# A change to a kernel

A Trainium2 kernel in raw Bass. Each change is traced through the code before it is run; then its result is given, and at the end why.

## The inputs

From the reference program:

~~~python
kernel_name = 'mk_audio_tower_d2_tok_audfeat512_r4_ba1c73'
~~~

The reference program's inputs, by name, type and shape:

~~~text
x: float32 [32, 750, 64]
L0_tok_W: float32 [1024, 128]
L0_tok_b: float32 [128]
L0_tok_gamma: float32 [128]
L0_tok_beta: float32 [128]
L0_attn_A_log: float32 [128, 16]
L0_attn_ln_gamma: float32 [128]
L0_attn_ln_beta: float32 [128]
L0_attn_delta_W: float32 [128, 1]
L0_attn_delta_b: float32 [1]
L0_attn_B_W: float32 [128, 2048]
L0_attn_B_b: float32 [2048]
L0_attn_C_W: float32 [128, 2048]
L0_attn_C_b: float32 [2048]
L0_attn_D_W: float32 [128, 128]
L0_attn_D_b: float32 [128]
L0_attn_D_scale: float32 [128]
L0_attn_key_W: float32 [128, 64]
L0_attn_key_b: float32 [64]
L0_attn_recall_W: float32 [64, 128]
L0_attn_recall_b: float32 [128]
L0_attn_gate_W: float32 [128, 1]
L0_attn_gate_b: float32 [1]
L0_attn_M: float32 [64, 64]
L0_ffn_w_gating: float32 [128, 6]
L0_ffn_gamma: float32 [128]
L0_ffn_w1: float32 [6, 128, 512]
L0_ffn_w2: float32 [6, 512, 128]
L1_attn_qkv_w: float32 [384, 128]
L1_attn_qkv_b: float32 [384]
L1_attn_rpb: float32 [16, 13]
L1_attn_proj_w: float32 [128, 128]
L1_attn_proj_b: float32 [128]
L1_ffn_router_w: float32 [11, 128]
L1_ffn_W1: float32 [6, 128, 341]
L1_ffn_b1: float32 [6, 341]
L1_ffn_W2: float32 [6, 341, 128]
L1_ffn_b2: float32 [6, 128]
~~~

## The kernel

This version passes the check below. Parts that the changes do not touch are left out, as marked.

~~~python
import math
from contextlib import ExitStack
import concourse.bass as bass
from concourse import mybir
def audio_tower(nc, t, out):
    f32 = mybir.dt.float32
    f32r = mybir.dt.float32r
    ALU = mybir.AluOpType
    ACT = mybir.ActivationFunctionType
    AX = mybir.AxisListType.X
    B, L, D = out.shape
    CB = 4
    NCH = B // CB
    NP = NCH // 2
    CT = CB * L
    TOK = B * L
    G = L + 1
    NS = 16
    NE = 6
    HID = 512
    HT = HID // D
    FF = 341
    FT = 3
    FR = FF - 2 * D
    K = 7
    HEADS = 16
    OH = K * HEADS
    NPART = 11
# ... lines 29 to 33 left out
    SCALE = float(D // HEADS) ** -0.5
# ... lines 35 to 45 left out
    with ctx:
        def sb(name, shape, dt=f32):
            return ctx.enter_context(nc.sbuf_tensor("s_" + name, shape, dt))
        def sem(name):
            return ctx.enter_context(nc.semaphore(name))
# ... lines 51 to 83 left out
        psum = ctx.enter_context(nc.psum_tensor("psum", [128, 8, 512], f32))
# ... lines 85 to 93 left out
        def take(*shape, parts=128):
            n = 1
            for s in shape:
                n *= s
            view = R[0:parts, taken[0]:taken[0] + n]
            taken[0] += n
            assert taken[0] <= R_COLS
            if len(shape) > 1:
                ax = "abcd"[:len(shape)]
                view = view.rearrange("p (" + " ".join(ax) + ") -> p " + " ".join(ax),
                                      **{x: s for x, s in zip(ax, shape)})
            return view
        def bank(b, parts=128, n=CT):
            return psum[0:parts, b, 0:n]
        def bank_tm(b):
            return psum[0:L, b, 0:CB * D].rearrange("p (j d) -> p j d", j=CB)
# ... lines 110 to 122 left out
        class Tally:
# ... lines 124 to 128 left out
            def wait(self, apart=False):
                (wait_apart(self.eng, self.sem, self.base + self.n) if apart
                 else self.eng.wait_ge(self.sem, self.base + self.n))
            def loop(self, trips, per):
                start = self.base + self.n
                with self.eng.Fori(0, trips) as i:
                    self.base, self.n = start + i * per, 0
                    yield i
# ... lines 137 to 141 left out
        def fm(tile, c):
            return tile[:, bass.ds(c * CT, CT)]
# ... lines 144 to 156 left out
        def norm_stats(dve, nm, step, src, u, two=False):
# ... lines 158 to 200 left out
        def norm_transposes(pe, nm, u, c, banks):
            for w in range(nm.n):
# ... lines 203 to 208 left out
                for j in range(CB):
                    ins = pe.transpose(psum[:, b, j * L:(j + 1) * L], (xs1 if w else xs)[:, u, j, :], ident[0:L, 0:L])
                ins.then_inc(nm.xT_ready, 1)
        def norm_copies(act, nm, u, c, banks, scale=None, bias=None, dst=xfm, hi=None):
            for w in range(nm.n):
                wait_apart(act, nm.xT_ready, 2 * nm.n + nm.n * c + w + 1)
                b = banks[w if nm.n == 2 else u]
                if w == 0:
                    if nm.n == 1 and hi is not None:
                        act.activation(fm(hi, c), bank(b), ACT.Copy)
                    ins = act.activation(dst[:, u] if dst is lgx else fm(dst, c), bank(b), ACT.Copy)
                else:
                    act.activation(fm(hi, c), bank(b), ACT.Identity, scale=scale, bias=bias)
                    ins = act.activation(fm(xnfm, c), bank(b), ACT.Identity, scale=scale, bias=bias)
# ... lines 223 to 226 left out
        y_fm = take(2, CT)
# ... lines 228 to 250 left out
        split_hi = sb("split_hi", [128, NE * FF], f32r)
        split_lo = sb("split_lo", [128, NE * FF], f32r)
# ... lines 253 to 272 left out
        sig = take(2, CT)
        cF = take(2, CT)
        lgx = take(2, CT)
# ... lines 276 to 298 left out
        before = take(L, parts=L)
# ... lines 300 to 318 left out
        rt_const, token_ready, ones_ready = sem("rt_const"), sem("token_ready"), sem("ones_ready")
        cnt_mm, cum_ready, cnt_read = sem("cnt_mm"), sem("cum_ready"), sem("cnt_read")
        tile_ready, slot_ready, id_ready = sem("tile_ready"), sem("slot_ready"), sem("id_ready")
        w1 = take(NE, HID)
        w2 = take(NE, HT, D)
        XN = take(B, XD, parts=L)
        xt = take(2, XD)
        xeT = take(2, TS)
        ot = take(2, D)
        w12_ready = sem("w12_ready")
        scat_done = sem("scat_done")
        xt_ready = [sem("xt_ready0"), sem("xt_ready1")]
        xT_mm = sem("xT_mm")
        xeT_ready = sem("xeT_ready")
        h_mm = sem("h_mm")
        hid_ready = sem("hid_ready")
        hT_mm = sem("hT_mm")
        hidT_ready = sem("hidT_ready")
        o_mm = sem("o_mm")
        ot_ready = sem("ot_ready")
        ot_stored = [sem("ot_stored0"), sem("ot_stored1")]
        og_ready = [sem("og_ready0"), sem("og_ready1")]
        d_end = taken[0]
        fresh()
        hid = take(2, HID)
        hidT = take(2, HT, TS)
# ... lines 345 to 356 stand in the diff
        v1 = take(NE, FF)
        v2 = take(NE, 2, D)
        v2b = take(NE, D, parts=FR)
        b1b = take(NE, parts=FR)
        b2T = take(NE)
        pwT = take(NE, NPART, parts=CB)
        diag = take(NE, CB, parts=CB)
        ones4 = take(D, parts=CB)
        assert d_end <= W_AT and taken[0] == W_AT + W_COLS
        fresh()
        qkv = take(2, 3, CT)
        prod = take(K, CT)
        S_fm = take(CT, parts=OH)
        P_tm = take(2, CB, OH, parts=L)
        P_fm = take(2, CT, parts=OH)
        pv = take(2, CT)
        pv_t = take(2, CT)
        mx = take(2, CB, HEADS, parts=L)
        sm = take(2, CB, HEADS, parts=L)
        qb = take(1)
        nE = Norm("e", 1)
        wE_ready, qb_ready = sem("wE_ready"), sem("qb_ready")
        qkv_mm, qkv_ready = sem("qkv_mm"), sem("qkv_ready")
        prod_r, S_mm, S_ready = sem("at_prod"), sem("S_mm"), sem("S_ready")
        ST_ready, sub_done, exp_done, P_ready = sem("ST_ready"), sem("sub_done"), sem("exp_done"), sem("P_ready")
        PT_ready, P_fm_ready = sem("PT_ready"), sem("P_fm_ready")
        pb_mm, pb_free = sem("pb_mm"), sem("pb_free")
        proj_mm = sem("proj_mm")
        fh = take(3, FT, CT)
        facc = take(CT)
        ftmp = take(2, CT)
# ... lines 388 to 391 left out
        euler = take(NPART, parts=CB)
        bias_added = sem("bias_added")
        ewp = take(NE, NPART, parts=CB)
# ... lines 395 to 420 left out
        def _(sp):
# ... lines 422 to 432 left out
            sp.dma_start(smallw[:, 0:NE + NPART], t["smallw"]).then_inc(wload, 16)
# ... lines 434 to 456 left out
            for dst, name in ((w_qkv, "w_qkv"), (w_proj, "w_proj"), (sel, "sel"), (spread, "spread"),
                              (rpb_w, "rpb_w"), (posc, "posc")):
# ... lines 459 to 473 left out
            for c in range(NCH):
                if c >= 2:
                    sp.wait_ge(og_ready[c % 2], 16 * (c // 2))
                sp.dma_start(seqs(OG, c), y_rows[c * CT:(c + 1) * CT].rearrange("(b l) d -> l b d", l=L))\
# ... lines 478 to 486 left out
        def _(pool):
# ... lines 488 to 555 left out
                pool.indirect_dma_start(y_rows, bass.IndirectOffsetOnAxis(ap=ids[:, n:n + 1], axis=0),
                                        ot[:, n % 2], None).then_inc(ot_stored[n % 2], 16)
            for u in range(2):
                pool.wait_ge(ot_stored[u], 16 * (NTILE // 2))
            stage_end(pool, 4)
            def rstd_e(c, u):
                wait_apart(pool, nE.var_ready, c + 1)
                norm_pool(pool, nE, step, u, c, nE.rstd_ready, False)
            def add_experts(f, lo, hi, first_wait=None):
                for layer, e, j in FFN[lo:hi]:
                    if (layer, j) == (2, FT - 1):
                        if e == 0 and first_wait is not None:
                            wait_apart(pool, fT_ready, first_wait)
                        wait_apart(pool, fo_free, f * NE + e + 3)
                        if e:
                            wait_apart(pool, facc_add, f * NE + e + 2)
                        a3, t3 = (x.rearrange("p (j l) -> p j l", j=CB) for x in (facc, ftmp[:, e % 2]))
                        other = bb.rearrange("p (j o) -> p j o", o=1).to_broadcast([D, CB, L]) if e == 0 else a3
                        pool.tensor_tensor(a3, t3, other, ALU.add).then_inc(facc_add, 1)
            step.add(pool.memset(euler, math.e))
            step.wait(True)
            def pool_chunk(c, u, att=True, ffn=True, out=True, nxt=True):
                f = c - 1
                if ffn:
                    pool.wait_ge(rt_max, f + 1)
                    pool.tensor_tensor(z[:, 1, 0:NPART], euler, z[:, 0, 0:NPART], ALU.pow).then_inc(rt_exp, 1)
                if att:
# ... lines 583 to 590 stand in the diff
                    for o in range(1, K):
                        wait_apart(pool, pb_free, c * K + o + 1)
# ... lines 593 to 598 stand in the diff
                    norm_pool(pool, nF, step, u, c, nF.rstd_ready, False)
                if ffn:
                    add_experts(f, 27 if att else 17, NF)
            rstd_e(0, 0)
            pool_chunk(0, 0, ffn=False, out=False)
            pool_chunk(1, 1, out=False)
            for c in range(2, NCH - 1):
                pool_chunk(c, c % 2)
            pool_chunk(NCH - 1, 1, nxt=False)
            pool_chunk(NCH, 0, att=False)
            stage_end(pool, 5)
        @block.scalar
        def _(act):
            act.wait_ge(cols_ready, 16)
            act.activation(A_pos[:, :], cols[:, at["A_log"]:at["A_log"] + NS], ACT.Exp).then_inc(prep_act, 1)
            act.sem_inc(y_fm_ready, 2)
            act.sem_inc(nA.xT_free, 2)
            def load_table(func, k):
                act.activation(unused[:, k:k + 1], ident[:, 0:1], func)
            def bias_copy(i):
                for u in range(2):
                    act.wait_ge(y_mm, i * 2 + u + 3)
                    act.wait_ge(yT_ready, i * 2 + u + 1)
                    act.activation(y_fm[:, u], bank(u), ACT.Identity, bias=col("tok_b"), scale=1.0)\
                        .then_inc(y_fm_ready, 1)
            def norms_fm(i):
# ... lines 625 to 659 left out
            def group(tile, u, h):
                return tile[:, u, h * HB * CT:(h + 1) * HB * CT].rearrange("p (s n) -> p s n", s=HB)
# ... lines 662 to 664 left out
            def silus(i, first=False):
                for u in range(2):
                    n = i * 2 + u
                    act.wait_ge(B_free, n + 1)
                    for h in range(NH):
                        wait_apart(act, bc_mm, n * 2 * NH + h + 1)
                        act.activation(group(bufB, u, h), psum[:, h * HB:(h + 1) * HB, 0:CT], ACT.Silu,
# ... lines 672 to 675 left out
                    for h in range(NH):
                        wait_apart(act, bc_mm, n * 2 * NH + NH + h + 1)
                        act.activation(group(bufC, u, h), psum[:, h * HB:(h + 1) * HB, 0:CT], ACT.Silu,
# ... lines 679 to 692 left out
            def gates(i):
                for u in range(2):
                    act.wait_ge(hm_mm, i * 2 + u + 1)
                    act.wait_ge(hm_free, i * 2 + u + 1)
                    act.activation(sig[:, u], bank(2 + u), ACT.Sigmoid, bias=col("gate_b"), scale=1.0)\
# ... lines 698 to 718 left out
            def gelu(t, u):
                act.wait_ge(hT_mm, t + 1)
                act.wait_ge(h_mm, t + 3)
                act.activation(hid[:, u], psum[:, 2 + u, 0:HID], ACT.Gelu).then_inc(hid_ready, 1)
            def rows_out(t, u, stored=None):
# ... lines 724 to 726 left out
                act.activation(ot[:, u], psum[:, 6 + u, 0:D], ACT.Copy).then_inc(ot_ready, 1)
# ... lines 728 to 740 left out
            act.mul(qb, col("qkv_b"), SCALE).then_inc(qb_ready, 1)
            act.wait_ge(qb_ready, 1)
            norm_copies(act, nE, 0, 0, (7, 7))
            act.sem_inc(nF.xT_free, 2)
            act.sem_inc(f_free, 2)
            def gelus(f, lo, hi):
                for layer, e, j in FFN[lo:hi]:
                    if layer == 1:
                        kk = D if j < 2 else FR
                        if j == 0:
                            act.wait_ge(fo_mm, f * NE + e + 1)
                        wait_apart(act, f_mm, (f * NE + e) * FT + j + 1)
                        act.activation(fh[0:kk, e % 3, j], bank(j % 2 if e % 2 == 0 else (j + 1) % 2, kk), ACT.Gelu,
                                       bias=col("b1", 2 * e + j) if j < 2 else b1b[:, e:e + 1], scale=1.0)\
                            .then_inc(f_free, 1)
            def act_chunk(c, u, att=True, ffn=True, nxt=True):
                f = c - 1
                if att:
                    for k, b in enumerate((6, 7, 3)):
                        act.wait_ge(qkv_mm, c * 3 + k + 1)
                        act.activation(qkv[:, u, k], bank(b), ACT.Identity,
                                       bias=qb if k == 0 else col("qkv_b", k),
                                       scale=SCALE if k == 0 else 1.0).then_inc(qkv_ready, 1)
                if ffn:
                    gelus(f, 0, 9)
                else:
# ... lines 767 to 773 stand in the diff
                    act.activation(P_tm[:, u], P_tm[:, u], ACT.Exp).then_inc(exp_done, 1)
                    if ffn:
                        load_table(ACT.Gelu, 1)
                if ffn:
                    gelus(f, 9, 17)
                if att:
                    act.wait_ge(PT_ready, c + 1)
                    act.activation(P_fm[:, u], bank(3, OH), ACT.Copy).then_inc(P_fm_ready, 1)
                if ffn:
                    gelus(f, 17, NF)
                if att and nxt:
                    norm_copies(act, nE, 1 - u, c + 1, (7, 7))
                if att:
                    norm_copies(act, nF, u, c, (5, 5), dst=xnfm, hi=xn_hi)
            act_chunk(0, 0, ffn=False)
            act_chunk(1, 1)
            for c in range(2, NCH - 1):
                act_chunk(c, c % 2)
            act_chunk(NCH - 1, 1, nxt=False)
            act_chunk(NCH, 0, att=False)
            stage_end(act, 5)
        @block.vector
        def _(dve):
            step = Tally(dve, dve_step)
            dve.wait_ge(wload, N_PREP)
            dve.wait_ge(cols_ready, 16)
            step.add(dve.tensor_tensor(w_D[:, :], wprep[:, 0, :], rows[:, 3, :], ALU.mult))
# ... lines 801 to 814 left out
            dve.tensor_copy(MR[:, :], psum[0:64, 7, 0:D]).then_inc(prep_cp, 1)
            dve.wait_ge(prep_mm, 2)
            step.add(dve.tensor_copy(w_mem[:, :], psum[:, 7, 0:D]))
            dve.tensor_tensor(mem_b[:, :], psum[:, 7, D:D + 1], col("recall_b"), ALU.add).then_inc(prep_read, 1)
# ... lines 819 to 849 left out
            def delta_arg(i):
                for u in range(2):
                    c = i * 2 + u
                    dve.wait_ge(delta_mm, c + 1)
                    dve.tensor_scalar(dl[:, bass.ds(c * CT + 1, CT)], bank(6 + u), col("delta_b"), 0.0, ALU.add, ALU.min)\
# ... lines 855 to 938 left out
            for h in range(NH):
                dve.wait_ge(skip_mm, h + 1)
                y3 = Y[:, h * HB * CT:(h + 1) * HB * CT].rearrange("p (s n) -> p s n", s=HB)
                dve.scalar_tensor_tensor(y3, psum[:, h * HB:(h + 1) * HB, 0:CT], skip_b[:, 0:1], y3, ALU.add, ALU.add)
# ... lines 943 to 946 left out
            def memory_read(i):
                for u in range(2):
# ... lines 949 to 951 left out
                    step.add(dve.scalar_tensor_tensor(cF[:, u], bank(u), mem_b[:, 0:1], sig[:, u], ALU.add, ALU.mult))
# ... lines 953 to 975 left out
            def choose(i):
# ... lines 977 to 980 left out
                step.add(dve.tensor_copy(lg8.rearrange("p (u j) e -> p u (j e)", u=2),
                                         psum[0:L, 6:8, LG0:LG0 + CB * NE]))
# ... lines 983 to 994 left out
            def place(i):
# ... lines 996 to 998 left out
                dve.tensor_tensor(rank, cum8, by_expert(psum[0:L, 0, LG0:LG0 + NE]), ALU.add).then_inc(cnt_read, 1)
# ... lines 1000 to 1035 left out
            tt(over, psum[0:1, 0, LG0:LG0 + NE].rearrange("p (e o) -> p e o", o=1).to_broadcast([1, NE, NTHR]),
# ... lines 1037 to 1065 left out
            tt(r3, r3, r1, ALU.add)
            step.add(dve.tensor_scalar(r3, r3, 1e-9, None, ALU.add))
            step.wait()
            step.add(dve.reciprocal(r3, r3))
            step.wait()
            tt(gate[:, :], r1, r3, ALU.mult)
            stage_end(dve, 3)
            dve.sem_inc(id_ready, 2)
            def tile_in(t, u):
                dve.wait_ge(xT_mm, t + 3)
                dve.tensor_copy(ids[:, bass.ds(t, 1)], xt[:, u, D:D + 1]).then_inc(id_ready, 1)
                dve.wait_ge(h_mm, t + 1)
                dve.tensor_scalar(xeT[:, u], psum[:, u, 0:TS], col("ffn_gamma"), None, ALU.mult).then_inc(xeT_ready, 1)
            def hidden_copy(t, u):
                dve.wait_ge(o_mm, t + 1)
                dve.wait_ge(hT_mm, t + 3)
                dve.tensor_copy(hidT[:, u].rearrange("p j t -> p (j t)"), psum[:, 4 + u, 0:HID]).then_inc(hidT_ready, 1)
            tile_in(0, 0)
            tile_in(1, 1)
            with dve.Fori(1, NTILE // 2) as i:
                for u in range(2):
                    tile_in(i * 2 + u, u)
                    hidden_copy(i * 2 + u - 2, u)
            hidden_copy(NTILE - 2, 0)
            hidden_copy(NTILE - 1, 1)
            stage_end(dve, 4)
            def first_experts(c, u):
# ... lines 1093 to 1101 stand in the diff
                norm_apply(dve, nE, u, c)
            dve.sem_inc(fo_free, 2)
            dve.sem_inc(facc_add, 2)
            for u in range(2):
                dve.sem_inc(out_done[u], 16)
            E0, E1 = K // 2, L - K // 2
            def per_head(x):
                return x.rearrange("p j (h o) -> p j h o", o=1).to_broadcast([L, CB, HEADS, K])
            def windowed(u, o, other, k, op_out):
                q3 = other.rearrange("p (j l) -> p j l", j=CB)
                k3 = qkv[:, u, k].rearrange("p (j l) -> p j l", j=CB)
                o3 = op_out.rearrange("p (j l) -> p j l", j=CB)
                yield o3[:, :, E0:E1], q3[:, :, E0:E1], k3[:, :, o:o + E1 - E0]
                for lo, at_k in ((0, o), (E1, L - K + o)):
                    yield (o3[:, :, lo:lo + E0], q3[:, :, lo:lo + E0],
                           k3[:, :, at_k:at_k + 1].to_broadcast([128, CB, E0]))
            N = slice(0, NPART)
            zz = [z[:, k, N] for k in range(8)]
            s1 = [zs[:, k:k + 1] for k in range(8)]
            def ts(o, a, x, y, p, q=None):
                if q is None:
                    step.add(dve.tensor_scalar(o, a, x, None, p))
                else:
                    step.add(dve.tensor_scalar(o, a, x, y, p, q))
                step.wait()
            def red(o, a, op):
# ... lines 1128 to 1135 left out
            def weigh_experts(f, lo, hi):
                for layer, e, j in FFN[lo:hi]:
                    if (layer, j) == (2, FT - 1):
# ... lines 1139 to 1141 left out
                        dve.tensor_tensor(ftmp[:, e % 2].rearrange("p (j l) -> p j l", j=CB),
                                          bank((2, 4)[e % 2]).rearrange("p (j l) -> p j l", j=CB), w, ALU.mult)\
                            .then_inc(fo_free, 1)
            def store_chunk(g, u, turn):
                dve.wait_ge(fT_ready, g + 1)
                dve.wait_ge(out_done[u], 16 * (turn + 1))
                dve.tensor_tensor(fo[:, u], bank_tm(6), seqs(H, g), ALU.add).then_inc(out_ready, 1)
            def dve_chunk(c, u, turn, att=True, ffn=True, out=True, nxt=True):
                f = c - 1
                if ffn:
                    dve.wait_ge(lgt_mm, f + 1)
                    ts(zz[0], psum[0:CB, 5, 448:448 + NPART], 1.0 / L, None, ALU.mult)
                    red(s1[0], zz[0], ALU.max)
                    dve.tensor_scalar(zz[0], zz[0], s1[0], None, ALU.subtract).then_inc(rt_max, 1)
                if att:
                    dve.wait_ge(qkv_ready, c * 3 + 3)
                    q3, k3 = (qkv[:, u, k].rearrange("p (j l) -> p j l", j=CB) for k in (0, 1))
                    p4 = prod.rearrange("p o (j l) -> p o j l", j=CB)
                    for lo, w0 in ((0, 0), (E1, L - K)):
                        dve.tensor_tensor(
                            p4[:, :, :, lo:lo + E0],
                            q3[:, :, lo:lo + E0].rearrange("p (o j) l -> p o j l", o=1).to_broadcast([D, K, CB, E0]),
                            k3[:, :, w0:w0 + K].rearrange("p j (o l) -> p o j l", l=1).to_broadcast([D, K, CB, E0]),
                            ALU.mult)
                    for o in range(K):
                        dve.tensor_tensor(p4[:, o, :, E0:E1], q3[:, :, E0:E1], k3[:, :, o:o + E1 - E0], ALU.mult)\
                            .then_inc(prod_r, 1)
                if not ffn:
                    dve.wait_ge(v1_hi_ready, 1)
                    dve.tensor_tensor(v1_lo[:, :, :], v1, v1_hi[:, :, :].bitcast(f32), ALU.subtract).then_inc(v1_split, 1)
                if ffn:
                    dve.wait_ge(rt_exp, f + 1)
                    red(s1[1], zz[1], ALU.add)
                    step.add(dve.reciprocal(s1[1], s1[1]))
                    step.wait()
                    ts(zz[1], zz[1], s1[1], None, ALU.mult)
                    first_largest(zz[1], s1[2], zz[2])
                    step.add(dve.scalar_tensor_tensor(zz[3], zz[2], -2.0, zz[1], ALU.mult, ALU.add))
                    step.wait()
                    first_largest(zz[3], s1[3], zz[4])
                    step.add(dve.tensor_tensor(zz[2], zz[2], zz[4], ALU.add))
                    tt(s1[4], s1[2], s1[3], ALU.add)
                    step.add(dve.reciprocal(s1[4], s1[4]))
                    step.wait()
                    step.add(dve.scalar_tensor_tensor(zz[5], zz[2], s1[4], zz[1], ALU.mult, ALU.mult))
                    step.wait()
                    if f == 0:
                        dve.wait_ge(wF_ready, 8 * 16)
                    tt(ewp, pwT, zz[5].rearrange("p (o k) -> p o k", o=1).to_broadcast([CB, NE, NPART]), ALU.mult)
                    red(ewr, ewp, ALU.add)
                    step.add(dve.scalar_tensor_tensor(ewr, ewr, 1e-6, ewr, ALU.is_gt, ALU.mult))
# ... lines 1193 to 1202 stand in the diff
                    dve.wait_ge(ST_ready, c + 1)
# ... lines 1204 to 1209 stand in the diff
                    step.wait()
                    step.add(dve.reciprocal(sm[:, u], sm[:, u]))
                    step.wait()
                    dve.tensor_tensor(p4, p4, per_head(sm[:, u]), ALU.mult).then_inc(P_ready, 1)
                if ffn:
                    dve.wait_ge(ew_mm, f + 1)
                    step.add(dve.tensor_copy(ew, psum[:, 5, 464:464 + NE * CB].rearrange("p (e b) -> p e b", e=NE)))
                    step.wait()
                    step.add(dve.tensor_tensor(ewb, ew, b2T.rearrange("p (e o) -> p e o", o=1).to_broadcast([D, NE, CB]),
                                               ALU.mult))
                    step.wait()
                    dve.tensor_reduce(bb, ewb.rearrange("p e b -> p b e"), AX, ALU.add).then_inc(ew_ready, 1)
# ... lines 1222 to 1227 stand in the diff
                            dve.wait_ge(pv_add, c * (K - 1) + o - 2)
                        dst_t = pv[:, u] if o == 0 else pv_t[:, o % 2]
                        for dst, a, b in windowed(u, o, bank(6 + o % 2), 2, dst_t):
                            ins = dve.tensor_tensor(dst, a, b, ALU.mult)
# ... lines 1232 to 1237 stand in the diff
                    dve.wait_ge(bias_added, c + 1)
                    step.add(dve.tensor_tensor(seqs(H, c), bank_tm(3), seqs(H, c), ALU.add))
                    step.wait(True)
                    norm_stats(dve, nF, step, seqs(H, c), u)
                    if nxt:
                        normed_e(c + 1, 1 - u)
                    dve.wait_ge(nF.rstd_ready, c + 1)
                    norm_apply(dve, nF, u, c)
                if ffn:
                    weigh_experts(f, 27 if att else 17, NF)
                if att:
                    dve.wait_ge(nF.xT_free, c + 3)
                    dve.tensor_tensor(fm(xn_lo, c), fm(xnfm, c), fm(xn_hi, c).bitcast(f32), ALU.subtract)\
# ... lines 1251 to 1257 stand in the diff
            for c in range(2, NCH - 1):
                dve_chunk(c, c % 2, c // 2)
            dve_chunk(NCH - 1, 1, NP - 1, nxt=False)
            dve_chunk(NCH, 0, NP, att=False)
            store_chunk(NCH - 1, 1, NP - 1)
            stage_end(dve, 5)
        @block.tensor
        def _(pe):
            pe.sem_inc(y_mm, 2)
            pe.sem_inc(yT_ready, 2)
            pe.sem_inc(nA.xT_ready, 4)
            pe.sem_inc(yT_free, 2)
            def embed(i):
                for u in range(2):
                    c = i * 2 + u
                    pe.wait_ge(xg_ready[u], 16 * (i + 1))
                    pe.wait_ge(y_fm_ready, c + 1)
                    x4 = xg[:, u].rearrange("p j (b g) -> p j b g", b=CB)
                    for n in range(8):
                        j, h = n // 2, n % 2
                        ins = pe.matmul(bank(u).rearrange("p (b l) -> p b l", b=CB), w_emb[:, j, h, :],
                                        x4[:, j, :, h:h + L], start=(n == 0), stop=(n == 7))
                    ins.then_inc(y_mm, 1)
            def to_tm(i):
                for u in range(2):
                    c = i * 2 + u
# ... lines 1284 to 1291 left out
            def delta(i):
                for u in range(2):
# ... lines 1294 to 1296 left out
                    pe.matmul(bank(6 + u), wprep[:, 1, :], fm(xnfm, c), start=True, stop=True).then_inc(delta_mm, 1)
# ... lines 1298 to 1302 left out
            pe.matmul(psum[0:64, 7, 0:D], wprep[0:64, 4, 0:64], wprep[0:64, 5, :], start=True, stop=True)\
                .then_inc(prep_mm, 1)
            pe.wait_ge(prep_cp, 1)
            pe.matmul(psum[:, 7, 0:D], wprep[0:64, 3, :], MR[:, :], start=True, stop=True)
            pe.matmul(psum[:, 7, D:D + 1], MR[:, :], keyb[:, :], start=True, stop=True).then_inc(prep_mm, 1)
# ... lines 1308 to 1320 left out
            def states(i, s):
                for u in range(2):
# ... lines 1323 to 1325 left out
                    for k in range(2):
                        for h in range(NH):
                            pe.wait_ge(bc_free, n * 2 * NH + k * NH + h + 1)
                            for c in range(h * HB, (h + 1) * HB):
                                a, b = c * CT, (c + 1) * CT
                                pe.matmul(bank(c), w_hi[:, s, u, k, :], xn_lo[:, a:b], start=True, stop=False)
                                pe.matmul(bank(c), w_lo[:, s, u, k, :], xn_hi[:, a:b], start=False, stop=False)
                                ins = pe.matmul(bank(c), w_hi[:, s, u, k, :], xn_hi[:, a:b], start=False, stop=True)
# ... lines 1334 to 1338 left out
            for c in range(NCH):
                pe.matmul(bank(c), w_D[:, :], xfm[:, c * CT:(c + 1) * CT], start=True, stop=False)
            for u in range(2):
                pe.wait_ge(prod_ready, NS - 1 + u)
                for c in range(NCH):
                    ins = pe.matmul(bank(c), ident[:, :], bufC[:, u, c * CT:(c + 1) * CT], start=False, stop=(u == 1))
# ... lines 1345 to 1349 left out
            def read_memory(i):
                for u in range(2):
                    c = i * 2 + u
                    pe.wait_ge(hm_free, c + 1)
                    pe.matmul(bank(u), w_mem[:, :], fm(Y, c), start=True, stop=True)
                    pe.matmul(bank(2 + u), wprep[:, 2, :], fm(Y, c), start=True, stop=True).then_inc(hm_mm, 1)
# ... lines 1356 to 1363 left out
            def logits(i):
                for u in range(2):
# ... lines 1366 to 1368 left out
                    for j in range(CB):
                        ins = pe.matmul(psum[0:L, 6 + u, LG0 + j * NE:LG0 + (j + 1) * NE],
# ... lines 1371 to 1376 left out
            def counts(i, total=False):
                n = psum[0:L, 0, LG0:LG0 + NE]
# ... lines 1379 to 1405 left out
            def tile_in(t, u):
                pe.wait_ge(xt_ready[u], 8 * (t - u) + 16)
                pe.transpose(psum[:, u, 0:TS], xt[:, u, 0:D], ident[:, :]).then_inc(xT_mm, 1)
# ... lines 1409 to 1416 left out
            def layer1(t, u, e):
                pe.wait_ge(xeT_ready, t + 1)
                pe.wait_ge(hid_ready, t + 1)
                pe.matmul(psum[:, 2 + u, 0:HID], xeT[:, u], w1[:, bass.ds(e, 1), :].rearrange("p a h -> p (a h)"),
                          start=True, stop=True).then_inc(h_mm, 1)
            def turn(t, u):
                pe.wait_ge(hid_ready, t + 3)
                for j in range(HT):
                    ins = pe.transpose(psum[:, 4 + u, j * TS:(j + 1) * TS], hid[:, u, j * D:(j + 1) * D], ident[:, :])
                ins.then_inc(hT_mm, 1)
            def layer2(t, u, e):
                pe.wait_ge(hidT_ready, t + 1)
                pe.wait_ge(ot_ready, t + 1)
                for j in range(HT):
                    ins = pe.matmul(psum[:, 6 + u, 0:D], hidT[:, u, j], w2[:, bass.ds(e, 1), j].rearrange("p a d -> p (a d)"),
# ... lines 1432 to 1436 left out
            def moe_step(t, u, more=True):
# ... lines 1438 to 1441 left out
                turn(t - 1, 1 - u)
# ... lines 1443 to 1451 left out
            turn(0, 0)
# ... lines 1453 to 1457 left out
            turn(NTILE - 1, 1)
# ... lines 1459 to 1466 left out
            def ffn(f, lo, hi):
                for layer, e, j in FFN[lo:hi]:
                    kk = D if j < 2 else FR
                    if layer == 1:
                        if (e, j) == (0, 0):
                            pe.wait_ge(xf_split, f + 1)
                        pe.wait_ge(f_free, (f * NE + e) * FT + j + 1)
                        o = bank(j % 2 if e % 2 == 0 else (j + 1) % 2, kk)
                        w_hi_, w_lo_ = v1_hi[:, e, j * D:j * D + kk], v1_lo[:, e, j * D:j * D + kk]
                        pe.matmul(o, w_hi_, fm(xn_lo, f), start=True, stop=False)
                        pe.matmul(o, w_lo_, fm(xn_hi, f), start=False, stop=False)
                        pe.matmul(o, w_hi_, fm(xn_hi, f), start=False, stop=True).then_inc(f_mm, 1)
                    else:
                        if j == 0:
                            pe.wait_ge(fo_free, f * NE + e + 1)
                            pe.wait_ge(f_free, 2 + (f * NE + e) * FT + FT)
                        w = v2[:, e, j, :] if j < 2 else v2b[:, e, :]
                        ins = pe.matmul(bank((2, 4)[e % 2]), w, fh[0:kk, e % 3, j], start=(j == 0), stop=(j == FT - 1))
                        if j == FT - 1:
                            ins.then_inc(fo_mm, 1)
            def result_tm(g):
                pe.wait_ge(facc_add, g * NE + NE + 2)
                for j in range(CB):
                    ins = pe.transpose(bank_tm(6)[:, j, :], facc[:, j * L:(j + 1) * L], ident[:, :])
                ins.then_inc(fT_ready, 1)
            def pe_chunk(c, u, att=True, ffn_=True, out=True, nxt=True):
                f = c - 1
                if att:
                    pe.wait_ge(nE.xT_free, c + 3)
                    for k, b in enumerate((6, 7, 3)):
                        pe.matmul(bank(b), w_qkv[:, k, :], fm(xfm, c), start=True, stop=True).then_inc(qkv_mm, 1)
                if ffn_:
                    pe.wait_ge(srep_ready, f + 1)
# ... lines 1500 to 1513 stand in the diff
                    wait_apart(pe, wc_ready, f + 1)
                    pe.matmul(psum[:, 5, 464:464 + NE * CB], ones4, ewd.rearrange("p e b -> p (e b)"),
                              start=True, stop=True).then_inc(ew_mm, 1)
                    ffn(f, 9, 11)
                if att:
                    pe.wait_ge(S_ready, c + 1)
                    for j in range(CB):
                        ins = pe.transpose(psum[0:L, 5, j * OH:(j + 1) * OH], S_fm[:, j * L:(j + 1) * L],
                                           ident[0:OH, 0:OH])
                    ins.then_inc(ST_ready, 1)
                if ffn_:
                    ffn(f, 11, 17)
                if att:
                    pe.wait_ge(P_ready, c + 1)
                    for j in range(CB):
                        ins = pe.transpose(psum[0:OH, 3, j * L:(j + 1) * L], P_tm[:, u, j], ident[0:L, 0:L])
                    ins.then_inc(PT_ready, 1)
                if ffn_:
                    ffn(f, 17, 19)
                if att:
                    pe.wait_ge(P_fm_ready, c + 1)
                    for o in range(K):
                        if o >= 2:
                            pe.wait_ge(pb_free, c * K + o - 1)
                        elif o == 0 and out:
                            pe.wait_ge(out_ready, c - 1)
                        pe.matmul(bank(6 + o % 2), spread[:, o, :], P_fm[:, u], start=True, stop=True).then_inc(pb_mm, 1)
                        if ffn_:
                            ffn(f, 19 + o, 20 + o)
                    if ffn_:
                        ffn(f, 26, 28)
                    pe.wait_ge(pv_add, c * (K - 1) + K - 1)
# ... lines 1546 to 1549 left out
                    if ffn_:
                        ffn(f, 28, 34)
                    if nxt:
                        norm_transposes(pe, nE, 1 - u, c + 1, (7, 7))
                    if ffn_:
                        ffn(f, 34, NF)
                    norm_transposes(pe, nF, u, c, (5, 5))
                elif ffn_:
                    ffn(f, 19, NF)
            pe_chunk(0, 0, ffn_=False, out=False)
# ... lines 1560 to 1564 left out
            pe_chunk(NCH - 1, 1, nxt=False)
            pe_chunk(NCH, 0, att=False)
# ... lines 1567 to 1569 left out
def kernel(**inp):
# ... lines 1571 to 1574 left out
    B, S, C = a["x"].shape
    L = (S - 16) // 8 + 1
    G, D, CB, NS, NE, K, HEADS = L + 1, 128, 4, 16, 6, 7, 16
    f = np.float32
    def c_(x):
        return np.ascontiguousarray(x)
    t = {}
    x = a["x"][:, :G * 8].reshape(B // CB, CB, G, 512).transpose(0, 3, 1, 2)
    t["xg"] = c_(x.reshape(B // CB, 4, 128, CB * G).transpose(0, 2, 1, 3))
    w = a["L0_tok_W"].reshape(C, 2, 8, D).transpose(2, 0, 1, 3).reshape(4, 128, 2, D)
    t["w_emb"] = c_(w.transpose(1, 0, 2, 3))
    one = lambda k: a[k].reshape(D, 1)
    b1 = a["L1_ffn_b1"]
    t["cols"] = c_(np.concatenate([
        one("L0_tok_b"), one("L0_attn_ln_gamma"), one("L0_attn_ln_beta"), one("L0_attn_D_b"),
        one("L0_attn_D_scale"), one("L0_attn_recall_b"), one("L0_ffn_gamma"),
        a["L1_attn_qkv_b"].reshape(3, D).T, a["L0_attn_A_log"], a["L0_attn_B_b"].reshape(D, NS),
        a["L0_attn_C_b"].reshape(D, NS), b1[:, :2 * D].reshape(NE * 2, D).T,
        np.broadcast_to(a["L0_attn_delta_b"].reshape(1, 1), (D, 1)),
        np.broadcast_to(a["L0_attn_gate_b"].reshape(1, 1), (D, 1))], axis=1))
    t["rows"] = c_(np.broadcast_to(np.stack([a["L0_tok_gamma"], a["L0_tok_beta"], a["L1_attn_proj_b"],
                                             a["L0_attn_D_scale"]])[None], (128, 4, D)))
    t["ident"] = np.eye(128, dtype=f)
    t["w_full"] = c_(np.stack([a["L0_attn_D_W"], np.broadcast_to(a["L0_attn_delta_W"], (D, D)),
                               np.broadcast_to(a["L0_attn_gate_W"], (D, D))], axis=1))
    t["key_WT"] = c_(a["L0_attn_key_W"].T)
    t["M_T"] = c_(a["L0_attn_M"].T)
    t["recall_W"] = a["L0_attn_recall_W"]
    t["key_b"] = a["L0_attn_key_b"].reshape(64, 1)
    t["smallw"] = c_(np.concatenate([a["L0_ffn_w_gating"], a["L1_ffn_router_w"].T], axis=1))
    t["prio"] = c_(np.broadcast_to(np.arange(16, 0, -1).astype(f)[None], (128, 16)))
# ... lines 1606 to 1611 left out
    XROWS = NE // 2 * RX + spare * 128
    t["x_init"] = np.zeros((XROWS, D + 4), f)
    t["x_init"][:, D] = TOK + np.arange(XROWS)
    empty = NE // 2 * RX + 128 * np.maximum(np.arange(NTILE) - TOK // 128, 0)
    t["token"] = np.zeros((L, B, 4), f)
    t["token"][:, :, 0] = np.arange(B)[None] * L + np.arange(L)[:, None]
    s = np.where(np.arange(NE) % 2 == 0, 1, -1)
    low = np.arange(NE) // 2 * RX
    first_n = np.where(s > 0, low - 1, -(low + RX)).astype(f)
    t["before"] = np.triu(np.ones((L, L), f), 1)
    t["first_n"] = np.zeros((L, NE), f)
    t["first_n"][0] = first_n
    t["sign"] = c_(np.broadcast_to(s.astype(f)[None], (L, NE)))
    t["thr"] = (first_n[:, None] + 128 * np.arange(NTHR)[None]).astype(f)[None]
    t["tile_no"] = np.arange(NTILE).astype(f)[None]
    t["tile_at"] = (np.where(s > 0, low, low + RX - 128)[None] - empty[:, None]
                    + 128 * s[None] * np.arange(NTILE)[:, None]).astype(f)[None]
    t["tile_rest"] = empty.astype(f)[None]
    rest = np.ones((L, NE, 8), f)
    rest[:, :, 0] = 0
    t["rest"] = rest
    bw = a["L0_attn_B_W"].reshape(D, D, NS).transpose(2, 0, 1)
    cw = a["L0_attn_C_W"].reshape(D, D, NS).transpose(2, 0, 1)
    t["wBC"] = c_(np.stack([bw, cw], axis=2).reshape(NS // 2, 2, D, 2, D).transpose(0, 2, 1, 3, 4))
    t["w1"] = c_(a["L0_ffn_w1"].transpose(1, 0, 2))
    t["w2"] = c_(a["L0_ffn_w2"].reshape(NE, 4, D, D).transpose(2, 0, 1, 3))
# ... lines 1638 to 1649 stand in the diff
    v = a["L1_ffn_W1"]
    t["v1"] = c_(v.transpose(1, 0, 2))
    t["v2"] = c_(a["L1_ffn_W2"][:, :2 * D].reshape(NE, 2, D, D).transpose(2, 0, 1, 3))
    t["v2b"] = c_(a["L1_ffn_W2"][:, 2 * D:].transpose(1, 0, 2))
    t["b1b"] = c_(b1[:, 2 * D:].T)
    t["b2T"] = c_(a["L1_ffn_b2"].T)
    parts = [(6,), (5, 1), (4, 2), (4, 1, 1), (3, 3), (3, 2, 1), (3, 1, 1, 1), (2, 2, 2), (2, 2, 1, 1),
             (2, 1, 1, 1, 1), (1, 1, 1, 1, 1, 1)]
    pw = np.zeros((11, NE), f)
    for i, p in enumerate(parts):
        for j, q in enumerate(p):
            pw[i, j] = q / 6
    t["pwT"] = c_(np.broadcast_to(pw.T[None], (CB, NE, 11)))
    t["diag"] = c_(np.broadcast_to(np.eye(CB, dtype=f)[:, None, :], (CB, NE, CB)))
    t["ones4"] = np.ones((CB, D), f)
    nc = bacc.Bacc("TRN2", target_bir_lowering=False, num_devices=1)
    f32 = mybir.dt.float32
    aps = {k: nc.dram_tensor("in_" + k, v.shape, f32, kind="ExternalInput").ap() for k, v in t.items()}
    out = nc.dram_tensor("out_0", (B, L, D), f32, kind="ExternalOutput").ap()
    audio_tower(nc, aps, out)
    r = run_bass_kernel_spmd(nc, [{"in_" + k: v for k, v in t.items()}], core_ids=[0])
    return r.results[0]["out_0"]
~~~

## The check

Each version is built for the chip and then run in the instruction-level simulator with its race detector on. The run must end, and the outputs must be finite and agree with the reference within bounds. A version can fail by a data race, a semaphore race, a deadlock, NaN or inf, wrong values, a read of memory that it has not written, or a refusal by the build. The simulator fills memory that was never written with NaN and refuses most reads of bytes that still belong to an earlier tile. The race detector takes semaphore waits and drains, with what follows from them, as order. Queue order serves between TensorE's matmuls and transposes, except in the row-tile case below; on another engine it does not order a compute instruction's write after an earlier compute instruction's read, whatever the distance. It also counts as data races, when nothing orders them, two engines on one PSUM bank and 32-partition quadrant, reads included; two matmuls from different row tiles of one tiling mode into one bank and quadrant; and two Pool instructions in which different Q7 cores both read or both write the same 16 partitions, the cores being counted from each operand's start partition. A wait on an engine's compute instruction covers its earlier compute instructions. Most reads of SBUF or PSUM bytes last written under another tensor's name are refused, padding included.

## Change 1, to the kernel above

~~~diff
--- before.py
+++ after.py
@@ -345,12 +345,12 @@
         assert taken[0] <= 6 * CT
         taken[0] = R_COLS - B * D
         OG = take(B, D, parts=L)
-        W_COLS = 3 * D + D + K * OH + K * D + OH + CT + NE * FF + 3 * NE * D + NE + NE + NE * NPART + NE * CB + D
+        W_COLS = 3 * D + D + K * 2 * HEADS + K * D + OH + CT + NE * FF + 3 * NE * D + NE + NE + NE * NPART + NE * CB + D
         W_AT = R_COLS - B * D - W_COLS
         taken[0] = W_AT
         w_qkv = take(3, D)
         w_proj = take(D)
-        sel = take(K, OH)
+        sel = take(K, 2 * HEADS)
         spread = take(K, D, parts=OH)
         rpb_w = take(OH, parts=K)
         posc = take(CT, parts=K)
@@ -583,8 +583,6 @@
                     wait_apart(pool, nE.xs_ready, c + 1)
                     h = seqs(H, c)
                     pool.tensor_tensor(h, h, rows[0:L, 2:3, :].to_broadcast([L, CB, D]), ALU.add).then_inc(bias_added, 1)
-                if att and nxt:
-                    rstd_e(c + 1, 1 - u)
                 if ffn:
                     add_experts(f, 0, 17, c - 1 if out else None)
                 if att:
@@ -593,6 +591,8 @@
                         pool.tensor_tensor(pv[:, u], pv[:, u], pv_t[:, o % 2], ALU.add).then_inc(pv_add, 1)
                         if o < K - 1:
                             wait_apart(pool, pv_add, c * (K - 1) + o)
+                    if nxt:
+                        rstd_e(c + 1, 1 - u)
                     if ffn:
                         add_experts(f, 17, 27)
                     wait_apart(pool, nF.var_ready, c + 1)
@@ -767,7 +767,7 @@
                     act.wait_ge(wF_ready, 8 * 16)
                     act.activation(v1_hi[:, :, :], v1, ACT.Copy).then_inc(v1_hi_ready, 1)
                 if att:
-                    act.wait_ge(S_mm, c + 1)
+                    act.wait_ge(S_mm, 4 * (c + 1))
                     act.activation(S_fm, bank(3, OH), ACT.Copy).then_inc(S_ready, 1)
                     load_table(ACT.Exp, 0)
                     act.wait_ge(sub_done, c + 1)
@@ -1093,9 +1093,11 @@
                 dve.wait_ge(og_ready[u], 8 * (c - u) + 16)
                 g = gate[:, bass.ds(c * CB, CB)].rearrange("p (j o) -> p j o", o=1).to_broadcast([L, CB, D])
                 step.add(dve.tensor_tensor(seqs(OG, c), seqs(OG, c), g, ALU.mult))
+                yield
                 step.wait()
                 step.add(dve.tensor_tensor(seqs(H, c), seqs(H, c), seqs(OG, c), ALU.add))
-                step.wait(True)
+                yield
+                step.wait()
                 norm_stats(dve, nE, step, seqs(H, c), u)
             def normed_e(c, u):
                 dve.wait_ge(nE.rstd_ready, c + 1)
@@ -1193,10 +1195,6 @@
                     step.wait()
                     dve.tensor_tensor(ewd, diag, ewr.rearrange("p (e o) -> p e o", o=1).to_broadcast([CB, NE, CB]),
                                       ALU.mult).then_inc(wc_ready, 1)
-                if att and nxt:
-                    first_experts(c + 1, 1 - u)
-                if out:
-                    store_chunk(c - 2, u, turn - 1)
                 if att:
                     s4 = psum[0:L, 5, 0:CB * OH].rearrange("p (j o h) -> p j h o", j=CB, o=K)
                     p4 = P_tm[:, u].rearrange("p j (o h) -> p j h o", o=K)
@@ -1204,6 +1202,8 @@
                     step.add(dve.tensor_reduce(mx[:, u], s4, AX, ALU.max))
                     step.wait()
                     dve.tensor_tensor(p4, s4, per_head(mx[:, u]), ALU.subtract).then_inc(sub_done, 1)
+                if out:
+                    store_chunk(c - 2, u, turn - 1)
                 if att:
                     dve.wait_ge(exp_done, c + 1)
                     step.add(dve.tensor_reduce(sm[:, u], p4, AX, ALU.add))
@@ -1222,6 +1222,7 @@
                     dve.wait_ge(ew_ready, f + 1)
                     weigh_experts(f, 0, 17)
                 if att:
+                    ahead = first_experts(c + 1, 1 - u) if nxt else iter(())
                     for o in range(K):
                         dve.wait_ge(pb_mm, c * K + o + 1)
                         if o >= 3:
@@ -1232,6 +1233,8 @@
                         ins.then_inc(pb_free, 1)
                         if ffn:
                             weigh_experts(f, 17 + o, 18 + o)
+                        if o in (1, 3, 5):
+                            next(ahead, None)
                     if ffn:
                         weigh_experts(f, 24, 27)
                     dve.wait_ge(proj_mm, c + 1)
@@ -1251,7 +1254,8 @@
                         .then_inc(xf_split, 1)
                     dve.tensor_reduce(srep, fm(xnfm, c).rearrange("p (b l) -> p b l", b=CB), AX, ALU.add)\
                         .then_inc(srep_ready, 1)
-            first_experts(0, 0)
+            for _ in first_experts(0, 0):
+                pass
             normed_e(0, 0)
             dve_chunk(0, 0, 0, ffn=False, out=False)
             dve_chunk(1, 1, 0, out=False)
@@ -1500,14 +1504,21 @@
                     pe.matmul(psum[0:CB, 5, 448:448 + NPART], srep, smallw[:, NE:NE + NPART], start=True, stop=True)\
                         .then_inc(lgt_mm, 1)
                     ffn(f, 0, 2)
-                for o in range(K):
-                    if att:
+                if ffn_:
+                    ffn(f, 2, 9)
+                if att:
+                    def quarter(q):
+                        return psum[32 * q:min(32 * q + 32, OH), 3, 0:CT]
+                    pe.wait_ge(qkv_ready, c * 3 + 3)
+                    for q in range(4):
+                        m = min(32, OH - 32 * q)
+                        pe.matmul(quarter(q), rpb_w[:, 32 * q:32 * q + m], posc, start=True, stop=False)
+                    for o in range(K):
+                        m = min(32, OH - 32 * (o % 4))
                         pe.wait_ge(prod_r, c * K + o + 1)
-                        pe.matmul(bank(3, OH), sel[:, o, :], prod[:, o], start=(o == 0), stop=False)
-                    if ffn_:
-                        ffn(f, 2 + o, 3 + o)
-                if att:
-                    pe.matmul(bank(3, OH), rpb_w, posc, start=False, stop=True).then_inc(S_mm, 1)
+                        ins = pe.matmul(quarter(o % 4), sel[:, o, 0:m], prod[:, o], start=False, stop=(o + 4 >= K))
+                        if o + 4 >= K:
+                            ins.then_inc(S_mm, 1)
                 if out:
                     result_tm(c - 2)
                 if ffn_:
@@ -1638,12 +1649,16 @@
     t["w_qkv"] = c_(a["L1_attn_qkv_w"].reshape(3, D, D).transpose(2, 0, 1))
     t["w_proj"] = c_(a["L1_attn_proj_w"].T)
     head = np.arange(D) // (D // HEADS)
-    sel = np.zeros((D, K, K * HEADS), f)
+    sel = np.zeros((D, K, 2 * HEADS), f)
+    spread = np.zeros((K * HEADS, K, D), f)
+    rpb_w = np.zeros((K, K * HEADS), f)
     for o in range(K):
-        sel[np.arange(D), o, o * HEADS + head] = 1
-    t["sel"] = sel
-    t["spread"] = c_(sel.transpose(2, 1, 0))
-    t["rpb_w"] = c_(np.stack([a["L1_attn_rpb"][:, c:c + K].T.reshape(-1) for c in range(K)]))
+        at_o = 2 * HEADS * (o % 4) + HEADS * (o // 4)
+        sel[np.arange(D), o, HEADS * (o // 4) + head] = 1
+        spread[at_o + head, o, np.arange(D)] = 1
+        for c in range(K):
+            rpb_w[c, at_o:at_o + HEADS] = a["L1_attn_rpb"][:, c + o]
+    t["sel"], t["spread"], t["rpb_w"] = sel, spread, rpb_w
     pos = np.arange(L)
     first = np.clip(pos - K // 2, 0, L - K) - pos + K - 1
     t["posc"] = c_(np.tile((first[None] == np.arange(K)[:, None]).astype(f), (1, CB)))
~~~

### Trace

1. The hunks in order.
   - W_COLS and `sel = take(K, 2 * HEADS)`: `sel` shrinks from 7·112 to 7·32 columns and W_AT rises by 560.
   - Pool: `rstd_e(c + 1, 1 - u)` moves behind the `pv_add` loop.
   - ScalarE: the `S_mm` threshold becomes 4(c+1).
   - VectorE: `first_experts` becomes a generator with two yields, and `step.wait(True)` becomes `step.wait()`.
   - VectorE: `store_chunk` moves behind `sub_done`. The generator is advanced at o = 1, 3, 5, and chunk 0 is drained by a for loop.
   - TensorE: bank 3 scores are formed in four partition quarters, bias first, after `ffn(f, 2, 9)`.
   - Host: `sel`, `spread` and `rpb_w` get a permuted row order.

2. Space. Both places use K·32, so `taken[0] == W_AT + W_COLS` holds. The block's end stays at R_COLS − B·D and its start rises, so the new block is a subset of the old one. `d_end <= W_AT` only gets easier. `sel` in DRAM is (128, 7, 32) and matches the tile.

3. Row order. `at_o` is 32(o%4)+16(o//4), which gives 0, 32, 64, 96, 16, 48, 80 for o = 0..6. Divided by 16 these are slots 0, 2, 4, 6, 1, 3, 5, a permutation of 0..6, so all 112 rows are covered once. The device view `"p j (o h) -> p j h o"` only takes max and sum over o, and subtracts and multiplies by one value per head, which do not depend on slot order. `spread[at_o + head, o, d] = 1` picks the right slot again. The old `rpb_w` held rpb[h, c+o] at o·16+h, and the new one holds the same value at at_o+h. The host variable `c` hides nothing, since the helper is `c_`.

4. Are the quarter shapes right? q = 0, 1, 2 give m = 32. For q = 3, m = 112−96 = 16, with output partitions 96:112. `sel[:, o, 0:m]` for o = 3 has ones in columns 0..15, within m = 16. For o = 4, q = 0, the ones sit in columns 16..31 and land on rows 16..31. For o = 6, q = 2, rows 80..95. Every shape agrees.

5. Accumulation. Does one quarter's start clear another's bits? The Trainium skill on PSUM says a first matmul clears the bank only over the quadrants that it writes. Each quarter is one quadrant, so `start=True` at q = 1 leaves q = 0 alone. The o matmuls then add with start False. Zeros in the other 16 columns add nothing. Quarter 3 gets the bias and o = 3 only. The sums equal the old ones up to rounding.

6. Row tiles. The bias matmul contracts 7 partitions starting at 0, and the `sel` matmuls contract all 128. These are different tiling modes, not two row tiles of one mode. All four bias matmuls share row position 0. Output starts 0, 32, 64 and 96 are legal column tiles. The row-tile conflict rule is not met, and queue order serves between them.

7. Bank 3 before the bias. The V matmul wrote bank 3 and ScalarE reads it with k = 2. The bias matmul no longer stands behind a `prod_r` wait, but `pe.wait_ge(qkv_ready, c * 3 + 3)` now precedes it and covers that read. The same wait covers bank 6 before `result_tm`. The weight-arrival wait for `rpb_w` and `posc` is in left-out lines. `w_qkv` and `sel` come from the same DMA loop.

8. `S_mm`. o + 4 ≥ 7 holds for o = 3, 4, 5, 6, so there are four increments per chunk. Chunk 0 reaches 4, chunk 1 reaches 8 and the last reaches 4·NCH. All come from TensorE, whose matmuls complete in order by the TensorE page. ScalarE waits for the full count, so no partial mixture can release it. VectorE rewrites `prod` only after `qkv_ready` of the next chunk, whose matmuls stand behind these in TensorE's order.

9. Can the new TensorE order deadlock? `ffn(f, 2, 9)` needs the GELUs of `gelus(f, 0, 9)`, which ScalarE issues after its three qkv reads and before `S_mm`. The qkv matmuls were issued first, so nothing in that prefix waits on S. The same FFN entries preceded S before. In chunk 0 ScalarE does `v1_hi` and then S, and VectorE does its products first, so no cycle appears.

10. `store_chunk(c-2)` after `sub_done`. It waits on `fT_ready` c−1, from `result_tm(c - 2)`, which TensorE issues before the score transposes. VectorE has passed ST_ready by then, so this is met. TensorE's `pe.wait_ge(out_ready, c - 1)` comes after `P_fm_ready`, which needs P_ready, and the store precedes that on VectorE. Bank 6 is not overwritten before the store reads it. For the final chunk with att False the store just runs in sequence.

11. Generator trips. At o = 1 it waits on `og_ready`, multiplies OG and yields. At o = 3 it does `step.wait()` and the H add, then yields. At o = 5 it waits and runs the whole `norm_stats`, and `next(ahead, None)` absorbs the end. The steps between are counted in one Tally, and the intervening products and weighings add none, so each wait names the right total. With nxt False, `iter(())` is harmless. The drained call at chunk 0 runs all three parts. `step.wait()` uses the plain `wait_ge` of the same value as `wait(True)`.

12. Pool and VectorE cycle. Pool reaches `rstd_e(c+1)` after six `pv_add`, needing `pb_free` up to o = 6. VectorE's products at o ≥ 3 need `pv_add` only to o−2, which Pool gives without `rstd_e`. `norm_stats` at o = 5 thus comes out before Pool needs `var_ready`. Could a weighing inside the loop need an add that Pool does later? The FFN order and that wait are left out. With two `ftmp` slots a weighing needs the expert two earlier, and Pool's (17, 27) additions stood behind the `pv_add` loop already. `rstd_e` only adds a dependency on something VectorE issues before the (24, 27) weighing.

13. Statistics overlap. Pool's `rstd_e(c+1)` may now still read while VectorE runs `norm_stats(dve, nF, step, seqs(H, c), u)`, since proj_mm no longer implies it. The nE call takes index 1−u and the nF call takes u. The scratch inside `norm_stats` and `norm_pool` is left out. The passed index separates them as far as is printed. `normed_e` waits on `nE.rstd_ready` before applying. H(c+1) is touched by Pool's bias only after `nE.xs_ready` c+2.

14. Weighing. The arithmetic, counts and PSUM order hold. The riskiest new access is the bias matmul into bank 3, closed by `pe.wait_ge(qkv_ready, c * 3 + 3)`. What remains open is the unseen norm scratch under the newly concurrent nE and nF work. The forecast is a pass.

Verdict before the run: it passes the check (chance of passing: 82 in 100).

### Result

The version passed the check.

## Why change 1 passed

A near version failed with a data race:

~~~text
PsumBankConflict: PSUM bank conflict (core 0): Activation READ(psum) and the earlier PE WRITE(psum) both use PSUM bank 3, partitions 0-31, and nothing orders them: the earlier instruction is PE instruction #1382 and engine Activation is only synchronized with PE instructions through #1381.
Prior Instruction I-6241 :  PE Matmult out=[dt.float32@psum_set+1536:[[4096, 32], [1, 368]]] in=[dt.float32@s_R_set+20397:[[29441, 7], [1, 368]], dt.float32@s_R_set+20285:[[29441, 7], [1, 32]]] start_tensor_calc=True stop_tensor_calc=False tile_size=(32, 32) tile_position=(0, 0) 
[cut]
~~~

From that version to this one:

~~~diff
--- before.py
+++ after.py
@@ -768,5 +768,5 @@
                     act.activation(v1_hi[:, :, :], v1, ACT.Copy).then_inc(v1_hi_ready, 1)
                 if att:
-                    act.wait_ge(S_mm, c + 1)
+                    act.wait_ge(S_mm, 4 * (c + 1))
                     act.activation(S_fm, bank(3, OH), ACT.Copy).then_inc(S_ready, 1)
                     load_table(ACT.Exp, 0)
@@ -1510,4 +1510,5 @@
                     def quarter(q):
                         return psum[32 * q:min(32 * q + 32, OH), 3, 0:CT]
+                    pe.wait_ge(qkv_ready, c * 3 + 3)
                     for q in range(4):
                         m = min(32, OH - 32 * q)
@@ -1517,5 +1518,6 @@
                         pe.wait_ge(prod_r, c * K + o + 1)
                         ins = pe.matmul(quarter(o % 4), sel[:, o, 0:m], prod[:, o], start=False, stop=(o + 4 >= K))
-                    ins.then_inc(S_mm, 1)
+                        if o + 4 >= K:
+                            ins.then_inc(S_mm, 1)
                 if out:
                     result_tm(c - 2)
~~~

The weakest place is the first bias matmul into bank 3. Before the change, the first score matmul stood behind `pe.wait_ge(prod_r, c * K + o + 1)`. VectorE reaches those products only after `dve.wait_ge(qkv_ready, c * 3 + 3)`, so ScalarE's read of V from bank 3 was already done. The bias now comes first, ahead of any `prod_r` wait. The added `pe.wait_ge(qkv_ready, c * 3 + 3)` restores that order.

The near version lacks that wait. Its message names PE #1382, with 7 partitions in and 32 out and start set: the bias matmul for q = 0. ScalarE is synchronized only through #1381. The ACT instruction is not printed. It is likely the k = 2 read, and likely in chunk 0, where `ffn_=False` puts the V matmul directly before the bias.

The deciding rule is the PSUM page's and the message's: two engines on one bank and quadrant need an order. Here the write could also replace V before it is read.

The other two hunks turn one `S_mm` increment into four. By the check's rule that a wait on an engine's compute instruction covers its earlier compute instructions, and the TensorE page's in-order completion, the single increment on the last matmul already covered all quarters. No run of a version with only the added wait is shown.

On a chip. No chip run of this version is shown, and a pass in the simulator leaves that open.

The trace in hindsight. The forecast was right. Step 7 decided it: it names ScalarE's k = 2 read of bank 3, sees that the bias has lost its `prod_r` wait, and closes it with the line that the near version lacks. Recounted: 784 − 224 = 560 columns, row slots 0, 2, 4, 6, 1, 3, 5, and four `S_mm` increments per chunk, at o = 3 to 6. The message's tile size (32, 32) at (0, 0) agrees with step 6. Steps 7 (arrival of the weights), 11 and 12 (the weighing's waits) and 13 (norm scratch) rested partly on left-out lines. The pass settles, for the checker only, that the overlapping nE and nF work neither races nor deadlocks.

To carry over. When a start matmul is moved ahead of the waits that used to precede the first write of a PSUM bank, find which other engine last read that bank and check that a wait on that read still stands before the new first write.
